# A change to a kernel

A Trainium2 kernel in raw Bass. Each change is traced through the code before it is run; then its result is given, and at the end why.

## The inputs

From the reference program:

~~~python
kernel_name = 'mk_vit_tower_d1_tok_img1024_r4_315dd4'
~~~

The reference program's inputs, by name, type and shape:

~~~text
x: float32 [32, 64, 64, 3]
L0_tok_weight: float32 [256, 768]
L0_attn_Wq: float32 [256, 1024]
L0_attn_Wk: float32 [256, 1024]
L0_attn_Wv: float32 [256, 1024]
L0_attn_Wo: float32 [1024, 256]
L0_attn_bo: float32 [256]
L0_ffn_gate_w: float32 [256, 8]
L0_ffn_gate_b: float32 [8]
L0_ffn_w1: float32 [8, 256, 512]
L0_ffn_b1: float32 [8, 512]
L0_ffn_w2: float32 [8, 256, 512]
L0_ffn_b2: float32 [8, 512]
L0_ffn_wg: float32 [8, 512, 512]
L0_ffn_bg: float32 [8, 512]
L0_ffn_w3: float32 [8, 512, 256]
L0_ffn_b3: float32 [8, 256]
~~~

## The kernel

This version passes the check below. Parts that the changes do not touch are left out, as marked.

~~~python
import concourse.bass as bass
from concourse import mybir
from contextlib import ExitStack
def vit_block_kernel(
    nc: bass.Bass,
    patches: bass.AP,
    tok_w: bass.AP,
    wq: bass.AP,
    wk: bass.AP,
    wv: bass.AP,
    wo: bass.AP,
    bo: bass.AP,
# ... lines 13 to 19 left out
):
# ... lines 21 to 28 left out
    P = 128
    TT, _, DC, _ = patches.shape
    TOK = TT * P
    H = tok_w.shape[1]
    HC = H // P
    INNER = wq.shape[1]
    DH = 64
    HEADS = INNER // DH
    IC = INNER // P
    SEQ = 16
    QUAD = 32
    NQ = P // QUAD
    E = gate_w.shape[1]
    TOPK = 2
    FC = ffn // P
    F = ffn
    EW = expert_w.shape[2]
    O_W1, O_W2, O_WG = 0, HC * F, 2 * HC * F
    O_B1 = O_WG + FC * F
    O_B2 = O_B1 + FC
    O_W3 = O_B2 + FC
    O_BG = O_W3 + FC * H
    OVER = (TOK * TOPK - 1) // P
    BLOCKS = E + OVER
    ITERS = BLOCKS + 1
    EXTRA = ITERS + 2 - E
    SCALE = 1.0 / ((1.0 / H ** 0.5) * (DC * P) ** 0.5)
    EPS = 1e-5
    BETA = 1.0 / DH ** 0.5
    MASKED = -3.0e38
    CONSTS = 21
    ctx = ExitStack()
    with ctx:
        def sb(name, shape, dt=f32):
            return ctx.enter_context(nc.sbuf_tensor(name, shape, dt))
        def sem(name):
            return ctx.enter_context(nc.semaphore(name))
# ... lines 66 to 74 stand in the diff
        ew = sb("ew", [P, 2, EW])
        b3_sb = sb("b3_sb", [P, 2, H])
        hbuf = sb("hbuf", [P, TT, H])
        nrm = sb("nrm", [P, TT, H])
        stats = sb("stats", [P, TT, 6])
        mv = sb("mv", [P, TT, 2])
        lnv = sb("lnv", [P, TT])
        rough = sb("rough", [P, TT])
        newton = sb("newton", [P, TT, 2])
        rstd = sb("rstd", [P, TT])
        nT = sb("nT", [P, HC, TOK])
# ... lines 86 to 95 left out
        ixf = sb("ixf", [P, TOPK, TT])
        iotai = sb("iotai", [P, P], i32)
        iota = sb("iota", [P, P])
        prowi = sb("prowi", [P, 1], i32)
        prow = sb("prow", [P, 2])
        pick = sb("pick", [P, TOPK, TT, E])
# ... lines 102 to 113 left out
        pickslot = sb("pickslot", [P, TOPK, TT, E])
        slotf = sb("slotf", [P, TOPK, TT])
        sloti = sb("sloti", [P, TOPK, TT], u32)
        jle = sb("jle", [P, EXTRA, E])
        etab = sb("etab", [P, E + EXTRA])
        etabi = sb("etabi", [P, E + EXTRA], i32)
        nbf = sb("nbf", [P, 1])
        nbi = sb("nbi", [P, 1], i32)
        gdiff = sb("gdiff", [P, TT])
        gth = sb("gth", [P, TT])
        prob = sb("prob", [P, TOPK, TT])
        rank = sb("rank", [P, TT, E])
# ... lines 126 to 148 stand in the diff
        p_x1, p_x2, p_gat, p_g, p_y = psA[:, 0, :], psA[:, 1, :], psB[:, 0, :], psB[:, 1, :], psC[:, 0, 0:H]
        x_loaded = [sem(f"x_loaded{t}") for t in range(TT)]
        tw_loaded, wv_loaded, wq_loaded, wk_loaded, wo_loaded, small_loaded = (
            sem(n) for n in ("tw_loaded", "wv_loaded", "wq_loaded", "wk_loaded", "wo_loaded", "small_loaded"))
        w12_loaded, wg_loaded, w3_loaded = ([sem(f"{n}{i}") for i in range(2)] for n in ("w12_loaded", "wg_loaded", "w3_loaded"))
        const_ready = sem("const_ready")
        tok_done, h_ready, stats_done, var_ready, ln_ready, rough_ready, newton_ready, rstd_ready, nrm_ready, nTp_done, nT_ready = (
            sem(n) for n in ("tok_done", "h_ready", "stats_done", "var_ready", "ln_ready", "rough_ready", "newton_ready", "rstd_ready", "nrm_ready", "nTp_done", "nT_ready"))
        v_done, v_evac, q_done, q_evac, k_done, k_evac = (
            sem(n) for n in ("v_done", "v_evac", "q_done", "q_evac", "k_done", "k_evac"))
        sc_done, sc_evac, mx_ready, sub_ready, exp_ready, rs_ready, rr_ready, p_ready, pT_ready = (
            sem(n) for n in ("sc_done", "sc_evac", "mx_ready", "sub_ready", "exp_ready", "rs_ready", "rr_ready", "p_ready", "pT_ready"))
        pv_done, o_ready, oTp_done, oT_ready, wo_done, hb_ready = (
            sem(n) for n in ("pv_done", "o_ready", "oTp_done", "oT_ready", "wo_done", "hb_ready"))
        lg_done, lg_ready, m8_ready, ix_ready, pick_ready, both_ready, absent_ready, cum_done, route, table_ready, slots_ready = (
# ... lines 164 to 175 stand in the diff
        rel_renewed = sem("rel_renewed")
        mix_ready, out_ready, out_stored = sem("mix_ready"), sem("out_ready"), sem("out_stored")
        block = ctx.enter_context(nc.Block())
        def fixed(b):
            return isinstance(b, int)
        def at_least(engine, signal, count):
            if not fixed(count) or count >= 1:
                engine.wait_ge(signal, count)
        def guarded(engine, n_blocks, block_no, stage, *args):
            if fixed(block_no) and block_no < E:
                if block_no >= 0:
                    stage(block_no, *args)
            else:
                with engine.If(n_blocks > block_no):
                    stage(block_no, *args)
        @block.sync
        def _(sp):
            sp.dma_start(tw_sb[:], tok_w.rearrange("(c p) h -> p c h", p=P)).then_inc(tw_loaded, 16)
            for t in range(TT):
                sp.dma_start(x_sb[:, t], patches[t]).then_inc(x_loaded[t], 16)
            sp.dma_start(wv_sb[:], wv.rearrange("(c p) n -> p c n", p=P)).then_inc(wv_loaded, 16)
            sp.dma_start(wq_sb[:], wq.rearrange("(c p) n -> p c n", p=P)).then_inc(wq_loaded, 16)
            sp.dma_start(wk_sb[:], wk.rearrange("(c p) n -> p c n", p=P)).then_inc(wk_loaded, 16)
            sp.dma_start(wo_sb[:], wo.rearrange("(c p) n -> p c n", p=P)).then_inc(wo_loaded, 16)
            def expert(b):
                return b if fixed(b) else sp.value_load(etabi[0:1, bass.ds(b, 1)], min_val=0, max_val=E - 1)
            def load(e, par, lo, hi, signal):
                sp.dma_start(ew[:, par, lo:hi], expert_w[bass.ds(e, 1), :, lo:hi].rearrange("e p n -> (e p) n")
                             ).then_inc(signal[par], 16)
            def load_w12(b, par):
                load(expert(b), par, 0, O_WG, w12_loaded)
            def load_wg(b, par):
                load(expert(b), par, O_WG, O_W3, wg_loaded)
            def load_w3(b, par):
                e = expert(b)
                load(e, par, O_W3, EW, w3_loaded)
                sp.dma_start(b3_sb[:, par], b3[bass.ds(e, 1), :].rearrange("e h -> (e h)").partition_broadcast(P)
                             ).then_inc(w3_loaded[par], 16)
            for b in range(2):
                load_w12(b, b)
# ... lines 216 to 229 stand in the diff
                sp.wait_ge(y_ready, b + 1)
                sp.dma_start(slot_rows[bass.ds(b * P, P), :], ysb[:, par]).then_inc(y_stored[par], 16)
            sp.wait_ge(rows_zeroed, 16)
            def turn(k, par, n_blocks=None):
                guarded(sp, n_blocks, k + 2, next_w12, par)
                if not fixed(k) or k >= 1:
                    guarded(sp, n_blocks, k + 1, next_wg, 1 - par)
                guarded(sp, n_blocks, k - 2, store_y, par)
                if not fixed(k) or k >= 2:
                    guarded(sp, n_blocks, k, next_w3, par)
            for k in range(4):
                turn(k, k % 2)
            sp.wait_ge(table_ready, 1)
            n_blocks = sp.value_load(nbi[0:1, 0:1], min_val=E, max_val=BLOCKS)
            with sp.Fori(2, ITERS // 2) as i:
                for par in range(2):
                    turn(2 * i + par, par, n_blocks)
            guarded(sp, n_blocks, BLOCKS - 1, store_y, (BLOCKS - 1) % 2)
            for t in range(TT):
                sp.wait_ge(out_ready, t + 1)
                sp.dma_start(out[t * P:(t + 1) * P, :], hbuf[:, t]).then_inc(out_stored, 16)
            sp.wait_ge(out_stored, 16 * TT)
        @block.gpsimd
        def _(pool):
# ... lines 254 to 258 left out
            nc.gpsimd.iota(iotai[:], pattern=[[1, P]], base=0, channel_multiplier=0).then_inc(const_ready, 1)
            nc.gpsimd.iota(prowi[:], pattern=[[0, 1]], base=0, channel_multiplier=1).then_inc(const_ready, 1)
# ... lines 261 to 270 left out
                pool.wait_ge(const_ready, 11 + q)
                nc.gpsimd.affine_select(out=m, in_=m, compare_op=ALU.is_ge, fill=MASKED, base=0,
                                        pattern=[[-1, QUAD]], channel_multiplier=1).then_inc(const_ready, 1)
            for q in range(NQ):
                m = mask[q * QUAD:(q + 1) * QUAD, 0:SEQ]
                pool.wait_ge(const_ready, 15 + q)
                nc.gpsimd.affine_select(out=m, in_=m, compare_op=ALU.is_gt, fill=MASKED, base=SEQ,
                                        pattern=[[0, SEQ]], channel_multiplier=-1).then_inc(const_ready, 1)
            pool.wait_ge(const_ready, 19)
# ... lines 280 to 300 stand in the diff
                guarded(pool, n_blocks, b, stored)
            pool.wait_ge(slots_ready, 1)
            for t in range(TT):
                for k in range(TOPK):
                    nc.gpsimd.indirect_dma_start(
                        out=ysel[:, k, t, :], out_offset=None, in_=slot_rows,
                        in_offset=bass.IndirectOffsetOnAxis(ap=sloti[:, k, t:t + 1], axis=0),
                        bounds_check=BLOCKS * P - 1, oob_is_err=True).then_inc(ysel_loaded[t], 16)
        @block.scalar
        def _(act):
# ... lines 311 to 314 left out
            act.dma_start(slot_rows[E * P:BLOCKS * P, :].rearrange("(b p) h -> p b h", p=P),
                          zrow[:].rearrange("p (a h) -> p a h", a=1).broadcast_to([P, OVER, H])).then_inc(rows_zeroed, 16)
            def deviation(n):
                t = n % TT
                act.wait_ge(var_ready, n + 1)
                nc.scalar.activation(lnv[:, t:t + 1], mv[:, t, 1:2], ACT.Ln, bias=eps_c[:]).then_inc(ln_ready, 1)
                act.wait_ge(ln_ready, n + 1)
                nc.scalar.activation(rough[:, t:t + 1], lnv[:, t:t + 1], ACT.Exp, scale=-0.5).then_inc(rough_ready, 1)
            def transposed_out(n, bank):
                act.wait_ge(nTp_done, n + 1)
                t = n % TT
                nc.scalar.activation(nT[:, :, t * P:(t + 1) * P], bank[:, t % 2, 0:HC * P].rearrange("p (c n) -> p c n", c=HC),
                                     ACT.Copy).then_inc(nT_ready, 1)
            for t in range(TT):
                act.wait_ge(tok_done, t + 1)
                nc.scalar.activation(hbuf[:, t], psA[:, t % 2, 0:H], ACT.Copy, scale=SCALE).then_inc(h_ready, 1)
                deviation(t)
            for t in range(TT):
                transposed_out(t, psB)
            for c in range(IC):
                act.wait_ge(q_done, c + 1)
                nc.scalar.activation(qT[:, c], psC[:, 2 * (c % 2), :], ACT.Copy, scale=BETA).then_inc(q_evac, 1)
            def exponentials(t):
                act.wait_ge(sub_ready, t + 1)
                nc.scalar.activation(sc[:, t % 2], sc[:, t % 2], ACT.Exp).then_inc(exp_ready, 1)
            def heads_out(t):
                act.wait_ge(pv_done, t + 1)
# ... lines 342 to 383 stand in the diff
            transposed_out(TT + 1, psA)
            transposed_out(TT + 2, psA)
            deviation(TT + 3)
# ... lines 387 to 395 stand in the diff
                at_least(act, z_ready, b)
# ... lines 397 to 431 stand in the diff
            with act.Fori(2, ITERS // 2) as i:
                for par in range(2):
                    turn(2 * i + par, par, n_blocks)
        @block.vector
        def _(dve):
            def layer_norm(n, source_ready, source_count):
                t = n % TT
                dve.wait_ge(source_ready, source_count)
                nc.vector.bn_stats(stats[:, t], hbuf[:, t]).then_inc(stats_done, 1)
                dve.wait_ge(stats_done, n + 1)
                nc.vector.bn_aggr(mv[:, t], stats[:, t]).then_inc(var_ready, 1)
            def layer_norm_end(n):
# ... lines 444 to 455 left out
                nc.vector.tensor_scalar(nrm[:, t], hbuf[:, t], mv[:, t, 0:1], rstd[:, t:t + 1], ALU.subtract, ALU.mult
                                        ).then_inc(nrm_ready, 1)
            def values_out(t):
                dve.wait_ge(v_done, t + 1)
                nc.vector.tensor_copy(v_sb[:, t], psC[:, 2 * (t % 2):2 * (t % 2) + 2, :].rearrange("p a n -> p (a n)")
# ... lines 461 to 470 left out
            nc.vector.tensor_scalar(sbase[:], iota[:, 0:E], float(P), None, ALU.mult).then_inc(route, 1)
            for c in range(IC):
                dve.wait_ge(k_done, c + 1)
                nc.vector.tensor_copy(kT[:, c], psC[:, 2 * (c % 2) + 1, :]).then_inc(k_evac, 1)
            def scores_out(t):
                b = t % 2
                dve.wait_ge(sc_done, t + 1)
                if t >= 2:
                    dve.wait_ge(pT_ready, t - 1)
                nc.vector.tensor_tensor(sc[:, b].rearrange("p (u c) k -> p u c k", u=2),
                                        psA[:, :, 0:IC * QUAD].rearrange("p u (c k) -> p u c k", c=IC),
                                        mask[:].rearrange("p (a b k) -> p a b k", a=1, b=1).broadcast_to([P, 2, IC, QUAD]),
# ... lines 483 to 486 left out
                nc.vector.tensor_tensor(sc[:, b], sc[:, b], mx[:, b].rearrange("p (h a) -> p h a", a=1).broadcast_to([P, HEADS, QUAD]),
                                        ALU.subtract).then_inc(sub_ready, 1)
            def probabilities(t):
# ... lines 490 to 498 left out
                if t >= 2:
                    dve.wait_ge(pv_done, t - 1)
                nc.vector.transpose(pT[:, b].rearrange("p h k -> p (h k)"), sc[:, b].rearrange("p h k -> p (h k)")
                                    ).then_inc(pT_ready, 1)
            def heads_transposed(t):
                dve.wait_ge(oTp_done, t + 1)
                nc.vector.tensor_copy(oT[:, :, t * P:(t + 1) * P].rearrange("p (a c) n -> p a c n", a=2),
                                      psB[:].rearrange("p a (c n) -> p a c n", n=P)).then_inc(oT_ready, 1)
            def hidden_out(t):
                dve.wait_ge(wo_done, t + 1)
                if t == 0:
# ... lines 510 to 532 stand in the diff
                dve.wait_ge(nh_ready, t + 1)
                nc.vector.tensor_tensor(nrm_parts[:, 1, t], nrm[:, t], nrm_parts[:, 0, t].bitcast(f32), ALU.subtract
                                        ).then_inc(nl_ready, 1)
            scores_out(0)
            values_out(2)
            probabilities(0)
# ... lines 539 to 549 stand in the diff
            scores_out(3)
            heads_transposed(1)
            probabilities(3)
            hidden_out(1)
            heads_transposed(2)
            layer_norm_end(TT + 1)
            norm_parts(1)
            hidden_out(2)
# ... lines 558 to 565 stand in the diff
                nc.vector.tensor_tensor(lg[:, t0:t1], psB[:, bank, 0:n * E].rearrange("p (t e) -> p t e", t=n),
                                        gb_sb[:].rearrange("p (a e) -> p a e", a=1).broadcast_to([P, n, E]), ALU.add
                                        ).then_inc(lg_ready, n)
                dve.wait_ge(lg_ready, t1)
                for t in range(t0, t1):
                    nc.vector.max(m8[:, t], lg[:, t]).then_inc(m8_ready, 1)
                for t in range(t0, t1):
                    dve.wait_ge(m8_ready, t + 1)
                    nc.vector.max_index(ix8[:, t], m8[:, t], lg[:, t]).then_inc(ix_ready, 1)
                dve.wait_ge(ix_ready, t1)
                nc.vector.tensor_copy(ixf[:, :, t0:t1], ix8[:, t0:t1, 0:TOPK].rearrange("p t k -> p k t")).then_inc(ixf_ready, n)
                dve.wait_ge(ixf_ready, t1)
                for k in range(TOPK):
                    nc.vector.tensor_tensor(pick[:, k, t0:t1], iota[:, 0:E].rearrange("p (a e) -> p a e", a=1).broadcast_to([P, n, E]),
                                            ixf[:, k, t0:t1].rearrange("p (t a) -> p t a", a=1).broadcast_to([P, n, E]),
                                            ALU.is_equal).then_inc(pick_ready, n)
                dve.wait_ge(pick_ready, TOPK * t1)
                nc.vector.tensor_tensor(both[:, t0:t1], pick[:, 0, t0:t1], pick[:, 1, t0:t1], ALU.add).then_inc(both_ready, n)
                dve.wait_ge(both_ready, t1)
                nc.vector.tensor_scalar(absent[:, t0:t1], both[:, t0:t1], -float(2 * TOK), float(2 * TOK), ALU.mult, ALU.add
# ... lines 586 to 598 left out
                return tile.rearrange("p (a e) -> p a e", a=1).broadcast_to([P, TT, E])
            def of_token(slots):
                for k in range(TOPK):
                    nc.vector.tensor_tensor(pickslot[:, k], pick[:, k], slots, ALU.mult).then_inc(route, 1)
                    chain[0] += 1
                dve.wait_ge(route, chain[0])
            dve.wait_ge(cum_done, 1)
            dve.wait_ge(absent_ready, TT)
# ... lines 607 to 647 stand in the diff
                if not fixed(b) or b >= 2:
# ... lines 649 to 661 stand in the diff
            step(nc.vector.tensor_copy(pos[:, TT], psC[:, 2, TT * E:(TT + 1) * E]))
            count = pos[:, TT]
            step(nc.vector.tensor_scalar(wk8[:, 0], count, float(P), None, ALU.is_gt))
            step(nc.vector.scalar_tensor_tensor(wk8[:, 1], count, float(2 * P), wk8[:, 0], ALU.is_gt, ALU.add))
            step(nc.vector.scalar_tensor_tensor(wk8[:, 2], count, float(3 * P), wk8[:, 1], ALU.is_gt, ALU.add))
            step(nc.vector.tensor_tensor_scan(cum[:], wk8[:, 2], zero8[:], 0.0, ALU.add, ALU.add))
            step(nc.vector.tensor_scalar(nbf[:], cum[:, E - 1:E], float(E), None, ALU.add))
            nc.vector.tensor_copy(nbi[:], nbf[:]).then_inc(route, 1)
            chain[0] += 1
            nc.vector.tensor_copy(etab[:, 0:E], iota[:, 0:E]).then_inc(route, 1)
            chain[0] += 1
            step(nc.vector.tensor_tensor(jle[:], cum[:].rearrange("p (a e) -> p a e", a=1).broadcast_to([P, EXTRA, E]),
                                         iota[:, 0:EXTRA].rearrange("p (j a) -> p j a", a=1).broadcast_to([P, EXTRA, E]), ALU.is_le))
# ... lines 675 to 677 left out
            step(nc.vector.tensor_tensor(obase[:], cum[:], wk8[:, 2], ALU.subtract))
            step(nc.vector.tensor_scalar(obase[:], obase[:], float(P), float((E - 1) * P), ALU.mult, ALU.add))
            step(nc.vector.tensor_tensor(obase[:], obase[:], sbase[:], ALU.subtract))
            step(nc.vector.tensor_scalar(over8[:], cumulated, float(P), None, ALU.is_ge))
            step(nc.vector.tensor_tensor(over8[:], over8[:], over_experts(obase[:]), ALU.mult))
            step(nc.vector.tensor_tensor(pos[:, 0:TT], cumulated, over_experts(sbase[:]), ALU.add))
            step(nc.vector.tensor_tensor(slot8[:], pos[:, 0:TT], over8[:], ALU.add))
            of_token(slot8[:])
            step(nc.vector.tensor_reduce(slotf[:], pickslot[:], AX.X, ALU.add))
# ... lines 687 to 696 stand in the diff
                    turn(2 * i + par, par, build_onehot, n_blocks)
            nc.vector.tensor_scalar(rel[:], slotf[:], -float(E * P), None, ALU.add).then_inc(rel_ready, 1)
# ... lines 699 to 705 stand in the diff
            nc.vector.tensor_scalar(prob[:, 1], gth[:], -0.5, 0.5, ALU.mult, ALU.add).then_inc(prob_step, 1)
            dve.wait_ge(prob_step, 3)
            for t in range(TT):
                dve.wait_ge(ysel_loaded[t], 16 * TOPK)
                nc.vector.scalar_tensor_tensor(hbuf[:, t], ysel[:, 0, t], prob[:, 0, t:t + 1], hbuf[:, t], ALU.mult, ALU.add
                                               ).then_inc(mix_ready, 1)
                dve.wait_ge(mix_ready, t + 1)
                nc.vector.scalar_tensor_tensor(hbuf[:, t], ysel[:, 1, t], prob[:, 1, t:t + 1], hbuf[:, t], ALU.mult, ALU.add
                                               ).then_inc(out_ready, 1)
        @block.tensor
        def _(pe):
            mm = nc.tensor.matmul
            pe.wait_ge(tw_loaded, 16)
            for t in range(TT):
# ... lines 720 to 722 left out
                for c in range(DC):
                    last = mm(psA[:, t % 2, 0:H], x_sb[:, t, c], tw_sb[:, c], start=(c == 0), stop=(c == DC - 1))
                last.then_inc(tok_done, 1)
            pe.wait_ge(const_ready, CONSTS)
            def transposes(n, bank):
# ... lines 728 to 731 left out
                for c in range(HC):
                    last = nc.tensor.transpose(bank[:, t % 2, c * P:(c + 1) * P], nrm[:, t, c * P:(c + 1) * P], ident[:])
                last.then_inc(nTp_done, 1)
            def values(t):
                pe.wait_ge(nT_ready, t + 1)
                if t >= 2:
                    pe.wait_ge(q_evac, IC - 3 + t)
                    pe.wait_ge(k_evac, IC - 3 + t)
                for a in range(2):
                    for c in range(HC):
                        last = mm(psC[:, 2 * (t % 2) + a, :], nT[:, c, t * P:(t + 1) * P],
                                  wv_sb[:, c, a * 512:(a + 1) * 512], start=(c == 0), stop=(c == HC - 1))
                last.then_inc(v_done, 1)
# ... lines 745 to 752 left out
            def project(c, w, bank, done, evacuated):
# ... lines 754 to 757 left out
                for a in range(HC):
                    last = mm(psC[:, bank, :], w[:, a, c * P:(c + 1) * P], nT[:, a, :], start=(a == 0), stop=(a == HC - 1))
                last.then_inc(done, 1)
            pe.wait_ge(wq_loaded, 16)
            pe.wait_ge(wk_loaded, 16)
            for c in range(IC):
                project(c, wq_sb, 2 * (c % 2), q_done, q_evac)
                project(c, wk_sb, 2 * (c % 2) + 1, k_done, k_evac)
            def scores(t):
                if t == 0:
                    pe.wait_ge(q_evac, IC)
                    pe.wait_ge(k_evac, IC)
                else:
                    pe.wait_ge(sc_evac, t)
                for c in range(IC):
                    for j in range(NQ):
                        tok = slice(t * P + j * QUAD, t * P + (j + 1) * QUAD)
                        for u in range(2):
                            last = mm(psA[j * QUAD:(j + 1) * QUAD, u, c * QUAD:(c + 1) * QUAD],
                                      qT[u * DH:(u + 1) * DH, c, tok], kT[u * DH:(u + 1) * DH, c, tok], start=True, stop=True)
                last.then_inc(sc_done, 1)
            def weigh_values(t):
# ... lines 780 to 784 left out
                for j in range(NQ):
                    quad = slice(j * QUAD, (j + 1) * QUAD)
                    for h in range(HEADS):
                        last = mm(psC[quad, 2 + h // IC, (h % IC) * DH:(h % IC + 1) * DH],
                                  pT[quad, t % 2, (h % 2) * IC + h // 2, :], v_sb[quad, t, h * DH:(h + 1) * DH],
                                  start=True, stop=True)
                last.then_inc(pv_done, 1)
            def transpose_heads(t):
# ... lines 793 to 795 left out
                for c in range(IC):
                    last = nc.tensor.transpose(psB[:, c // 4, (c % 4) * P:(c % 4 + 1) * P], o_tok[:, t % 2, c * P:(c + 1) * P], ident[:])
                last.then_inc(oTp_done, 1)
            def project_out(t):
# ... lines 800 to 802 left out
                for c in range(IC):
                    last = mm(psC[:, t % 2, 0:H], oT[:, c, t * P:(t + 1) * P], wo_sb[:, c], start=(c == 0), stop=(c == IC - 1))
                last.then_inc(wo_done, 1)
            def logits(t0, t1, bank):
                pe.wait_ge(nT_ready, TT + t1)
                for t in range(t0, t1):
                    for c in range(HC):
                        last = mm(psB[:, bank, (t - t0) * E:(t - t0 + 1) * E], nT[:, c, t * P:(t + 1) * P], gw_sb[:, c],
                                  start=(c == 0), stop=(c == HC - 1))
                last.then_inc(lg_done, 1)
# ... lines 813 to 834 left out
            project_out(3)
            transposes(TT + 2, psA)
            logits(0, TT - 1, 0)
            transposes(TT + 3, psA)
            logits(TT - 1, TT, 1)
            for t in range(TT + 1):
                pe.wait_ge(both_ready, min(t + 1, TT))
                for a in range(min(t + 1, TT)):
# ... lines 843 to 899 stand in the diff
            n_blocks = pe.value_load(nbi[0:1, 0:1], min_val=E, max_val=BLOCKS)
            with pe.Fori(2, ITERS // 2) as i:
                for par in range(2):
                    turn(2 * i + par, par, n_blocks)
            guarded(pe, n_blocks, BLOCKS - 1, down, (BLOCKS - 1) % 2)
def kernel(**inputs):
    import numpy as _np
    import concourse.bacc as _bacc
    from concourse import mybir as _mybir
    from concourse.bass_utils import run_bass_kernel_spmd as _run
    P, PATCH = 128, 16
# ... lines 911 to 934 left out
    for name, a in laid.items():
        a = _np.ascontiguousarray(a)
        arrays[f"in_{name}"] = a
        args.append(nc.dram_tensor(f"in_{name}", a.shape, _mybir.dt.from_np(a.dtype), kind="ExternalInput").ap())
    blocks = e + (2 * tokens - 1) // P
    args.append(nc.dram_tensor("slot_rows", (blocks * P, h), _mybir.dt.float32, kind="Internal").ap())
    args.append(nc.dram_tensor("out_0", (tokens, h), _mybir.dt.float32, kind="ExternalOutput").ap())
# ... lines 942 to 944 left out
~~~

## The check

Each version is built for the chip and then run in the instruction-level simulator with its race detector on. The run must end, and the outputs must be finite and agree with the reference within bounds. A version can fail by a data race, a semaphore race, a deadlock, NaN or inf, wrong values, a read of memory that it has not written, or a refusal by the build. The simulator fills memory that was never written with NaN and refuses most reads of bytes that still belong to an earlier tile.

## Change 1, to the kernel above

~~~diff
--- before.py
+++ after.py
@@ -66,9 +66,18 @@
         early = sb("early", [P, DC * (TOK + H)])
         x_sb = early[:, 0:DC * TOK].rearrange("p (t c n) -> p t c n", t=TT, c=DC)
         tw_sb = early[:, DC * TOK:DC * (TOK + H)].rearrange("p (c h) -> p c h", c=DC)
-        x2s, z, s = (early[:, a * F:(a + 1) * F].rearrange("p (c n) -> p c n", c=FC) for a in range(3))
+        x2s, zT, sT = (early[:, a * F:(a + 1) * F].rearrange("p (c n) -> p c n", c=FC) for a in range(3))
         o_tok = early[:, 0:2 * INNER].rearrange("p (a n) -> p a n", a=2)
         ysb = early[:, 3 * F:3 * F + 2 * H].rearrange("p (a h) -> p a h", a=2)
+        wq_sb = sb("wq_sb", [P, HC, INNER])
+        wk_sb = sb("wk_sb", [P, HC, INNER])
+        wv_sb = sb("wv_sb", [P, HC, INNER])
+        wo_sb = sb("wo_sb", [P, IC, H])
+        qT = sb("qT", [P, IC, TOK])
+        kT = sb("kT", [P, IC, TOK])
+        v_sb = sb("v_sb", [P, TT, INNER])
+        oT = sb("oT", [P, IC, TOK])
+        ysel = qT[:, 0:TOPK * TT * H // TOK, :].rearrange("p a n -> p (a n)").rearrange("p (k t h) -> p k t h", k=TOPK, t=TT)
         bo_sb = sb("bo_sb", [P, H])
         gw_sb = sb("gw_sb", [P, HC, E])
         gb_sb = sb("gb_sb", [P, E])
@@ -126,23 +135,10 @@
         rank_b = sb("rank_b", [P, 2, TT])
         nrm_parts = sb("nrm_parts", [P, 2, TT, H], f32r)
         rel = sb("rel", [P, TOPK, TT])
-        onehot = sb("onehot", [P, 2, TT, P], f32r)
+        onehot = sb("onehot", [P, TT, 2 * P], f32r)
         eps_c = sb("eps_c", [P, 1])
         zrow = sb("zrow", [P, H])
-        xT = sb("xT", [P, 2, 2, HC, P], f32r)
-        zT = sb("zT", [P, 2, 2, FC, P], f32r)
-        W = HC * INNER
-        with nc.sbuf_tensor("attention", [P, 12, W], f32) as attention:
-            (wq_sb, wk_sb, wv_sb), wo_sb = ([attention[:, a].rearrange("p (c n) -> p c n", c=HC) for a in range(3)],
-                                            attention[:, 3].rearrange("p (c n) -> p c n", c=IC))
-            qT, kT, oT = (attention[:, a:a + 2].rearrange("p a (c n) -> p (a c) n", n=TOK) for a in (4, 6, 10))
-            v_sb = attention[:, 8:10].rearrange("p a (t n) -> p (a t) n", n=INNER)
-        parts = sb("parts", [P, 11, W], f32r)
-        ysel = sb("ysel", [P, TOPK, TT, H])
-        sT = parts[:, 3, 0:4 * F].rearrange("p (b a c n) -> p b a c n", b=2, a=2, c=FC)
-        w12_parts = [(parts[:, 0, 0:2 * HC * F], parts[:, 1, 0:2 * HC * F]), (parts[:, 6, 0:2 * HC * F], parts[:, 7, 0:2 * HC * F])]
-        wg_parts = [(parts[:, 2, 0:FC * F], parts[:, 4, 0:FC * F]), (parts[:, 8, 0:FC * F], parts[:, 9, 0:FC * F])]
-        w3_parts = [(parts[:, a, 0:FC * H], parts[:, a, FC * H:2 * FC * H]) for a in (5, 10)]
+        xT = sb("xT", [P, HC, 2 * P])
         psA = ctx.enter_context(nc.psum_tensor("psA", [P, 2, 512], f32))
         psB = ctx.enter_context(nc.psum_tensor("psB", [P, 2, 512], f32))
         psC = ctx.enter_context(nc.psum_tensor("psC", [P, 4, 512], f32))
@@ -164,12 +160,10 @@
             sem(n) for n in ("lg_done", "lg_ready", "m8_ready", "ix_ready", "pick_ready", "both_ready", "absent_ready", "cum_done", "route", "table_ready", "slots_ready"))
         prob_step, gth_ready = sem("prob_step"), sem("gth_ready")
         h1_ready, ixf_ready = sem("h1_ready"), sem("ixf_ready")
-        rel_ready, hot_part, hot_ready, gat_done, xT_ready, up_done, x2_ready, z_ready, zh_ready, zl_ready = (
-            sem(n) for n in ("rel_ready", "hot_part", "hot_ready", "gat_done", "xT_ready", "up_done", "x2_ready", "z_ready", "zh_ready", "zl_ready"))
-        g_done, s_ready, sh_ready, sl_ready, y_done, y_ready, rank_ready, nh_ready, nl_ready = (
-            sem(n) for n in ("g_done", "s_ready", "sh_ready", "sl_ready", "y_done", "y_ready", "rank_ready", "nh_ready", "nl_ready"))
-        w12h_ready, w12l_ready, wgh_ready, wgl_ready, w3h_ready, w3l_ready = (
-            sem(n) for n in ("w12h_ready", "w12l_ready", "wgh_ready", "wgl_ready", "w3h_ready", "w3l_ready"))
+        rel_ready, hot_part, hot_ready, gat_done, xT_ready, up_done, x2_ready, z_ready = (
+            sem(n) for n in ("rel_ready", "hot_part", "hot_ready", "gat_done", "xT_ready", "up_done", "x2_ready", "z_ready"))
+        g_done, s_ready, y_done, y_ready, rank_ready, nh_ready, nl_ready = (
+            sem(n) for n in ("g_done", "s_ready", "y_done", "y_ready", "rank_ready", "nh_ready", "nl_ready"))
         y_stored = [sem(f"y_stored{i}") for i in range(2)]
         ysel_loaded = [sem(f"ysel_loaded{i}") for i in range(TT)]
         rows_zeroed = sem("rows_zeroed")
@@ -216,14 +210,12 @@
                 load_wg(b, b)
                 load_w3(b, b)
             def next_w12(b, par):
-                sp.wait_ge(w12l_ready, 2 * b - 2)
+                sp.wait_ge(up_done, b - 1)
                 load_w12(b, par)
             def next_wg(b, par):
-                sp.wait_ge(wgl_ready, b - 1)
-                sp.wait_ge(z_ready, b - 1)
+                sp.wait_ge(g_done, b - 1)
                 load_wg(b, par)
             def next_w3(b, par):
-                sp.wait_ge(w3l_ready, b - 1)
                 sp.wait_ge(y_ready, b - 1)
                 load_w3(b, par)
             def store_y(b, par):
@@ -280,21 +272,8 @@
             nc.gpsimd.tensor_copy(iota[:], iotai[:]).then_inc(const_ready, 1)
             pool.wait_ge(const_ready, 20)
             nc.gpsimd.tensor_copy(prow[:, 0:1], prowi[:]).then_inc(const_ready, 1)
-            def wg_low(b, par):
-                pool.wait_ge(wgh_ready, b + 1)
-                if fixed(b) and b < 2:
-                    pool.wait_ge(*((sc_done, TT) if b == 0 else (pv_done, TT)))
-                else:
-                    pool.wait_ge(g_done, b - 1)
-                nc.gpsimd.tensor_tensor(wg_parts[par][1], ew[:, par, O_WG:O_B1], wg_parts[par][0].bitcast(f32), ALU.subtract
-                                        ).then_inc(wgl_ready, 1)
-            for b in range(4):
-                wg_low(b, b % 2)
             pool.wait_ge(table_ready, 1)
             n_blocks = pool.value_load(nbi[0:1, 0:1], min_val=E, max_val=BLOCKS)
-            with pool.Fori(2, ITERS // 2) as i:
-                for par in range(2):
-                    guarded(pool, n_blocks, 2 * i + par, wg_low, par)
             def stored(b):
                 pool.wait_ge(y_stored[b % 2], 16 * (b // 2 + 1))
             for b in range(E - 2, BLOCKS):
@@ -342,42 +321,15 @@
                 if t >= 2:
                     act.wait_ge(oTp_done, t - 1)
                 nc.scalar.activation(o_tok[:, t % 2].rearrange("p (a n) -> p a n", a=2), psC[:, 2:4, :], ACT.Copy).then_inc(o_ready, 1)
-            def w12_high(b, par, half):
-                act.wait_ge(w12_loaded[par], 8 * (b - par) + 16)
-                if fixed(b) and b < 2:
-                    act.wait_ge(*((q_done, IC) if b == 0 else (sc_done, TT)))
-                else:
-                    act.wait_ge(up_done, b - 1)
-                at = slice(half * HC * F, (half + 1) * HC * F)
-                nc.scalar.activation(w12_parts[par][0][:, at], ew[:, par, at], ACT.Copy).then_inc(w12h_ready, 1)
-            def wg_high(b, par):
-                act.wait_ge(wg_loaded[par], 8 * (b - par) + 16)
-                if fixed(b) and b < 2:
-                    act.wait_ge(*((v_done, TT) if b == 0 else (pv_done, TT)))
-                else:
-                    act.wait_ge(g_done, b - 1)
-                nc.scalar.activation(wg_parts[par][0], ew[:, par, O_WG:O_B1], ACT.Copy).then_inc(wgh_ready, 1)
-            def w3_high(b, par):
-                act.wait_ge(w3_loaded[par], 16 * (b - par) + 32)
-                if fixed(b) and b < 2:
-                    act.wait_ge(*((sc_done, TT) if b == 0 else (wo_done, TT)))
-                else:
-                    act.wait_ge(y_done, b - 1)
-                nc.scalar.activation(w3_parts[par][0], ew[:, par, O_W3:O_BG], ACT.Copy).then_inc(w3h_ready, 1)
-            w12_high(0, 0, 0)
-            w12_high(0, 0, 1)
             exponentials(0)
             exponentials(1)
             heads_out(0)
-            wg_high(0, 0)
             exponentials(2)
             heads_out(1)
             deviation(TT)
             exponentials(3)
             heads_out(2)
             deviation(TT + 1)
-            w12_high(1, 1, 0)
-            w12_high(1, 1, 1)
             heads_out(3)
             deviation(TT + 2)
             transposed_out(TT, psA)
@@ -387,9 +339,9 @@
             transposed_out(TT + 3, psA)
             act.wait_ge(prob_step, 1)
             nc.scalar.activation(gth[:], gdiff[:], ACT.Tanh, scale=0.5).then_inc(gth_ready, 1)
-            def x_out(b, par):
-                act.wait_ge(gat_done, b + 1)
-                nc.scalar.activation(xT[:, par].rearrange("p a c n -> p (a c n)"), p_gat, ACT.Copy).then_inc(xT_ready, 1)
+            def x_out(b):
+                act.wait_ge(gat_done, b // 2 + 1)
+                nc.scalar.activation(xT[:].rearrange("p c n -> p (c n)"), p_gat, ACT.Copy).then_inc(xT_ready, 1)
             def x2_out(b, par):
                 act.wait_ge(up_done, b + 1)
                 act.wait_ge(wg_loaded[par], 8 * (b - par) + 16)
@@ -397,35 +349,20 @@
                 for c in range(FC):
                     nc.scalar.activation(x2s[:, c], p_x2[:, c * P:(c + 1) * P], ACT.Identity, bias=ew[:, par, O_B2 + c:O_B2 + c + 1]
                                          ).then_inc(x2_ready, 1)
-            def z_high(b, par):
-                act.wait_ge(z_ready, b + 1)
-                at_least(act, g_done, b - 1)
-                nc.scalar.activation(zT[:, par, 0], z, ACT.Copy).then_inc(zh_ready, 1)
             def silu(b, par):
                 act.wait_ge(g_done, b + 1)
                 act.wait_ge(w3_loaded[par], 16 * (b - par) + 32)
-                at_least(act, sl_ready, b)
+                at_least(act, y_done, b)
                 for c in range(FC):
-                    nc.scalar.activation(s[:, c], p_g[:, c * P:(c + 1) * P], ACT.Silu, bias=ew[:, par, O_BG + c:O_BG + c + 1]
+                    nc.scalar.activation(sT[:, c], p_g[:, c * P:(c + 1) * P], ACT.Silu, bias=ew[:, par, O_BG + c:O_BG + c + 1]
                                          ).then_inc(s_ready, 1)
-                act.wait_ge(s_ready, FC * (b + 1))
-                at_least(act, y_done, b - 1)
-                nc.scalar.activation(sT[:, par, 0], s, ACT.Copy).then_inc(sh_ready, 1)
             def turn(k, par, n_blocks=None):
-                guarded(act, n_blocks, k + 1, w12_high, 1 - par, 0)
                 guarded(act, n_blocks, k, x2_out, par)
-                guarded(act, n_blocks, k + 1, x_out, 1 - par)
-                guarded(act, n_blocks, k + 1, w12_high, 1 - par, 1)
-                guarded(act, n_blocks, k, z_high, par)
-                if not fixed(k) or k >= 1:
-                    guarded(act, n_blocks, k, wg_high, par)
+                if par == 1:
+                    guarded(act, n_blocks, k + 1, x_out)
                 guarded(act, n_blocks, k - 1, silu, 1 - par)
-                guarded(act, n_blocks, k - 1, w3_high, 1 - par)
-            x_out(0, 0)
-            x2_out(0, 0)
-            x_out(1, 1)
-            z_high(0, 0)
-            for k in range(1, 4):
+            x_out(0)
+            for k in range(4):
                 turn(k, k % 2)
             act.wait_ge(table_ready, 1)
             n_blocks = act.value_load(nbi[0:1, 0:1], min_val=E, max_val=BLOCKS)
@@ -510,23 +447,6 @@
                     dve.wait_ge(hb_ready, TT)
                 nc.vector.tensor_tensor(hbuf[:, t], psC[:, t % 2, 0:H], hbuf[:, t], ALU.add).then_inc(h1_ready, 1)
                 layer_norm(TT + t, h1_ready, t + 1)
-            def w12_low(b, par, half):
-                dve.wait_ge(w12h_ready, 2 * b + half + 1)
-                if fixed(b) and b < 2:
-                    dve.wait_ge(*((k_done, IC) if b == 0 else (sc_done, TT)))
-                else:
-                    dve.wait_ge(up_done, b - 1)
-                at = slice(half * HC * F, (half + 1) * HC * F)
-                nc.vector.tensor_tensor(w12_parts[par][1][:, at], ew[:, par, at], w12_parts[par][0][:, at].bitcast(f32), ALU.subtract
-                                        ).then_inc(w12l_ready, 1)
-            def w3_low(b, par):
-                dve.wait_ge(w3h_ready, b + 1)
-                if fixed(b) and b < 2:
-                    dve.wait_ge(*((sc_done, TT) if b == 0 else (wo_done, TT)))
-                else:
-                    dve.wait_ge(y_done, b - 1)
-                nc.vector.tensor_tensor(w3_parts[par][1], ew[:, par, O_W3:O_BG], w3_parts[par][0].bitcast(f32), ALU.subtract
-                                        ).then_inc(w3l_ready, 1)
             def norm_parts(t):
                 dve.wait_ge(nrm_ready, TT + t + 1)
                 nc.vector.tensor_copy(nrm_parts[:, 0, t], nrm[:, t]).then_inc(nh_ready, 1)
@@ -539,11 +459,9 @@
             scores_out(1)
             values_out(3)
             probabilities(1)
-            w12_low(0, 0, 0)
             scores_out(2)
             heads_transposed(0)
             probabilities(2)
-            w12_low(0, 0, 1)
             hidden_out(0)
             layer_norm_end(TT)
             norm_parts(0)
@@ -558,8 +476,6 @@
             heads_transposed(3)
             layer_norm_end(TT + 2)
             norm_parts(2)
-            w12_low(1, 1, 0)
-            w12_low(1, 1, 1)
             def choose(t0, t1, bank, done):
                 n = t1 - t0
                 dve.wait_ge(lg_done, done)
@@ -607,41 +523,32 @@
             nc.vector.tensor_tensor(rank[:], cumulated, absent[:], ALU.add).then_inc(rank_ready, 1)
             def build_onehot(b, par):
                 dve.wait_ge(rank_ready, 1)
-                at_least(dve, gat_done, b - 1)
+                at_least(dve, gat_done, b // 2)
                 nc.vector.tensor_copy(rank_b[:, par], rank[:, :, bass.ds(b, 1)].rearrange("p t a -> p (t a)")).then_inc(rel_ready, 1)
                 dve.wait_ge(rel_ready, b + 1)
                 for t in range(TT):
-                    nc.vector.tensor_scalar(onehot[:, par, t], iota[:], rank_b[:, par, t:t + 1], None, ALU.is_equal
+                    nc.vector.tensor_scalar(onehot[:, t, par * P:(par + 1) * P], iota[:], rank_b[:, par, t:t + 1], None, ALU.is_equal
                                             ).then_inc(hot_ready, 1)
             def build_over_onehot(b, par):
                 dve.wait_ge(rel_ready, b + 1)
-                dve.wait_ge(gat_done, b - 1)
+                dve.wait_ge(gat_done, b // 2)
                 for t in range(TT):
-                    nc.vector.tensor_scalar(onehot[:, par, t], iota[:], rel[:, 0, t:t + 1], None, ALU.is_equal
+                    nc.vector.tensor_scalar(onehot[:, t, par * P:(par + 1) * P], iota[:], rel[:, 0, t:t + 1], None, ALU.is_equal
                                             ).then_inc(hot_part, 1)
                 for t in range(TT):
                     dve.wait_ge(hot_part, TT * (b - E) + t + 1)
-                    nc.vector.scalar_tensor_tensor(onehot[:, par, t], iota[:], rel[:, 1, t:t + 1], onehot[:, par, t].bitcast(f32),
+                    nc.vector.scalar_tensor_tensor(onehot[:, t, par * P:(par + 1) * P], iota[:], rel[:, 1, t:t + 1], onehot[:, t, par * P:(par + 1) * P].bitcast(f32),
                                                    ALU.is_equal, ALU.add).then_inc(hot_ready, 1)
                 dve.wait_ge(hot_ready, TT * (b + 1))
                 nc.vector.tensor_scalar(rel[:], rel[:], -float(P), None, ALU.add).then_inc(rel_ready, 1)
             def gated(b, par):
                 dve.wait_ge(up_done, b + 1)
-                at_least(dve, zh_ready, b)
-                at_least(dve, zl_ready, b)
+                at_least(dve, g_done, b)
                 for c in range(FC):
                     dve.wait_ge(x2_ready, FC * b + c + 1)
-                    multiplied = nc.vector.scalar_tensor_tensor(z[:, c], p_x1[:, c * P:(c + 1) * P], ew[:, par, O_B1 + c:O_B1 + c + 1],
+                    multiplied = nc.vector.scalar_tensor_tensor(zT[:, c], p_x1[:, c * P:(c + 1) * P], ew[:, par, O_B1 + c:O_B1 + c + 1],
                                                                 x2s[:, c], ALU.add, ALU.mult)
                 multiplied.then_inc(z_ready, 1)
-            def z_low(b, par):
-                dve.wait_ge(zh_ready, b + 1)
-                at_least(dve, g_done, b - 1)
-                nc.vector.tensor_tensor(zT[:, par, 1], z, zT[:, par, 0].bitcast(f32), ALU.subtract).then_inc(zl_ready, 1)
-            def s_low(b, par):
-                dve.wait_ge(sh_ready, b + 1)
-                at_least(dve, y_done, b - 1)
-                nc.vector.tensor_tensor(sT[:, par, 1], s, sT[:, par, 0].bitcast(f32), ALU.subtract).then_inc(sl_ready, 1)
             def y_out(b, par):
                 dve.wait_ge(y_done, b + 1)
                 dve.wait_ge(w3_loaded[par], 16 * (b - par) + 32)
@@ -649,13 +556,10 @@
                     dve.wait_ge(y_stored[par], 8 * (b - par))
                 nc.vector.tensor_tensor(ysb[:, par], p_y, b3_sb[:, par], ALU.add).then_inc(y_ready, 1)
             def turn(k, par, onehots, n_blocks=None):
-                guarded(dve, n_blocks, k - 2, s_low, par)
-                guarded(dve, n_blocks, k + 2, onehots, par)
-                guarded(dve, n_blocks, k + 1, w12_low, 1 - par, 0)
                 guarded(dve, n_blocks, k, gated, par)
-                guarded(dve, n_blocks, k + 1, w12_low, 1 - par, 1)
-                guarded(dve, n_blocks, k, z_low, par)
-                guarded(dve, n_blocks, k - 1, w3_low, 1 - par)
+                if par == 1:
+                    for u in range(2):
+                        guarded(dve, n_blocks, k + 1, lambda b: onehots(b + u, u))
                 guarded(dve, n_blocks, k - 2, y_out, par)
             build_onehot(0, 0)
             build_onehot(1, 1)
@@ -687,10 +591,7 @@
             nc.vector.tensor_copy(sloti[:], slotf[:]).then_inc(slots_ready, 1)
             nc.vector.tensor_tensor(gdiff[:], m8[:, :, 0], m8[:, :, 1], ALU.subtract).then_inc(prob_step, 1)
             n_blocks = dve.value_load(nbi[0:1, 0:1], min_val=E, max_val=BLOCKS)
-            build_onehot(2, 0)
-            gated(0, 0)
-            z_low(0, 0)
-            for k in range(1, 4):
+            for k in range(4):
                 turn(k, k % 2, build_onehot)
             with dve.Fori(2, E // 2 - 1) as i:
                 for par in range(2):
@@ -699,7 +600,6 @@
             with dve.Fori(E // 2 - 1, ITERS // 2) as i:
                 for par in range(2):
                     turn(2 * i + par, par, build_over_onehot, n_blocks)
-            guarded(dve, n_blocks, BLOCKS - 1, s_low, (BLOCKS - 1) % 2)
             guarded(dve, n_blocks, BLOCKS - 1, y_out, (BLOCKS - 1) % 2)
             dve.wait_ge(gth_ready, 1)
             nc.vector.tensor_scalar(prob[:, 0], gth[:], 0.5, 0.5, ALU.mult, ALU.add).then_inc(prob_step, 1)
@@ -843,57 +743,51 @@
                     last = mm(psC[:, 2, t * E:(t + 1) * E], tri[:] if a == t else ones[:], both[:, a],
                               start=(a == 0), stop=(a == min(t, TT - 1)))
             last.then_inc(cum_done, 1)
-            PARTS = ((0, 0), (1, 0), (0, 1))
-            def gather(b, par):
-                pe.wait_ge(hot_ready, TT * (b + 1))
+            def gather(b):
+                pe.wait_ge(hot_ready, TT * (b + 2))
                 if fixed(b) and b == 0:
                     pe.wait_ge(nl_ready, TT)
-                at_least(pe, xT_ready, b)
-                for part in range(2):
-                    for c in range(HC):
-                        at = (part * HC + c) * P
+                at_least(pe, xT_ready, b // 2)
+                for c in range(HC):
+                    for part in range(2):
                         for t in range(TT):
-                            last = mm(p_gat[:, at:at + P], nrm_parts[:, part, t, c * P:(c + 1) * P], onehot[:, par, t],
-                                      start=(t == 0), stop=(t == TT - 1))
+                            last = mm(p_gat[:, c * 2 * P:(c + 1) * 2 * P], nrm_parts[:, part, t, c * P:(c + 1) * P], onehot[:, t],
+                                      start=(part == 0 and t == 0), stop=(part == 1 and t == TT - 1))
                 last.then_inc(gat_done, 1)
             def up(b, par):
-                pe.wait_ge(xT_ready, b + 1)
-                pe.wait_ge(w12l_ready, 2 * b + 2)
+                pe.wait_ge(xT_ready, (b - par) // 2 + 1)
+                pe.wait_ge(w12_loaded[par], 8 * (b - par) + 16)
                 at_least(pe, z_ready, b)
                 for bank, matrix in ((p_x2, O_W2), (p_x1, O_W1)):
                     for f in range(FC):
-                        for n, (w, x) in enumerate(PARTS):
-                            for c in range(HC):
-                                at = matrix + c * F + f * P
-                                last = mm(bank[:, f * P:(f + 1) * P], w12_parts[par][w][:, at:at + P], xT[:, par, x, c],
-                                          start=(n == 0 and c == 0), stop=(n == 2 and c == HC - 1))
+                        for c in range(HC):
+                            at = matrix + c * F + f * P
+                            last = mm(bank[:, f * P:(f + 1) * P], ew[:, par, at:at + P], xT[:, c, par * P:(par + 1) * P],
+                                      start=(c == 0), stop=(c == HC - 1))
                 last.then_inc(up_done, 1)
             def gate(b, par):
-                pe.wait_ge(zl_ready, b + 1)
-                pe.wait_ge(wgl_ready, b + 1)
+                pe.wait_ge(z_ready, b + 1)
+                pe.wait_ge(wg_loaded[par], 8 * (b - par) + 16)
                 at_least(pe, s_ready, FC * b)
                 for g in range(FC):
-                    for n, (w, x) in enumerate(PARTS):
-                        for c in range(FC):
-                            at = c * F + g * P
-                            last = mm(p_g[:, g * P:(g + 1) * P], wg_parts[par][w][:, at:at + P], zT[:, par, x, c],
-                                      start=(n == 0 and c == 0), stop=(n == 2 and c == FC - 1))
+                    for c in range(FC):
+                        at = O_WG + c * F + g * P
+                        last = mm(p_g[:, g * P:(g + 1) * P], ew[:, par, at:at + P], zT[:, c], start=(c == 0), stop=(c == FC - 1))
                 last.then_inc(g_done, 1)
             def down(b, par):
-                pe.wait_ge(sl_ready, b + 1)
-                pe.wait_ge(w3l_ready, b + 1)
+                pe.wait_ge(s_ready, FC * (b + 1))
+                pe.wait_ge(w3_loaded[par], 16 * (b - par) + 32)
                 at_least(pe, y_ready, b)
-                for n, (w, x) in enumerate(PARTS):
-                    for c in range(FC):
-                        last = mm(p_y, sT[:, par, x, c], w3_parts[par][w][:, c * H:(c + 1) * H],
-                                  start=(n == 0 and c == 0), stop=(n == 2 and c == FC - 1))
+                for c in range(FC):
+                    last = mm(p_y, sT[:, c], ew[:, par, O_W3 + c * H:O_W3 + (c + 1) * H], start=(c == 0), stop=(c == FC - 1))
                 last.then_inc(y_done, 1)
             def turn(k, par, n_blocks=None):
                 guarded(pe, n_blocks, k, up, par)
-                guarded(pe, n_blocks, k + 1, gather, 1 - par)
+                guarded(pe, n_blocks, k - 2, down, par)
+                if par == 1:
+                    guarded(pe, n_blocks, k + 1, gather)
                 guarded(pe, n_blocks, k - 1, gate, 1 - par)
-                guarded(pe, n_blocks, k - 2, down, par)
-            gather(0, 0)
+            gather(0)
             for k in range(4):
                 turn(k, k % 2)
             pe.wait_ge(table_ready, 1)
~~~

### Trace

1. The diff, hunk by hunk.
   - Buffers: `z`, `s` become `zT`, `sT`, slices of `early`. The weights, `qT`, `kT`, `v_sb`, `oT` become plain tensors, and `ysel` becomes a view of `qT`. `parts`, the old `xT`/`zT` pairs and `attention` go.
   - `onehot` becomes `[P, TT, 2 * P]` and `xT` becomes `[P, HC, 2 * P]`; each holds a pair of blocks, single-buffered.
   - Semaphores `zh/zl/sh/sl` and `w12h..w3l` go.
   - SP: `next_w12`, `next_wg`, `next_w3` wait on `up_done`, `g_done`, `y_ready`.
   - Pool: `wg_low` and its loop go.
   - ACT: the `*_high` helpers go; `x_out` runs once per pair; `turn` is reordered.
   - DVE: the `*_low` helpers go; one-hots are built in pairs at `par == 1`, after `gated`; the prologue `build_onehot(2, 0)` goes.
   - PE: `gather` per pair (psB bank 0); `up`, `gate`, `down` read `ew` directly; `turn` is reordered to up, down, gather, gate.

2. Sizes. `values` writes two halves of 512, so INNER = 1024 and IC = 8. `project_out(3)` and `transposes(TT + 3, psA)` fit TT = 4, so TOK = 512. Four x 128 columns of `p_gat` held the old high and low halves, giving HC = 2 and H = 256. `ysel` takes 2*4*256//512 = 4 of the 8 rows of `qT`, so the view fits. Space: the old overlap of `attention` (12 x 8 KiB) with `parts` is replaced by 32 KiB of weights plus 64 KiB of `qT`, `kT`, `v_sb`, `oT`. `xT` shrinks to 2 KiB and the separate `zT` and `ysel` go, so the total does not grow.

3. Is `ysel` over `qT` safe? `scores` reads `qT`; the indirect DMAs into `ysel` follow `slots_ready` and the `y_stored` waits, all downstream of attention on PE and DVE. It closes there. `o_tok` overlaps `x2s`: `x2_out(0)` waits `up_done`, and PE issues `up(0)` after its head transposes. The Trainium skill says matmuls complete in program order, so that closes too.

4. Weight reloads. `next_w12(b)` waits `up_done >= b - 1`, meaning `up(b-2)` has finished with that parity. `next_wg(b)` waits `g_done >= b - 1`; `gate(b-2)` waited `z_ready >= b - 1`, so the bias reads of `gated` and `x2_out` are past. `next_w3(b)` waits `y_ready >= b - 1`, which follows `down`, `silu` and the read of `b3_sb`. Counts for b = 2, par 0: `8 * 2 + 16` = 32, the second load. All right.

5. PSUM groups in `gather`: for each c, `start=(part == 0 and t == 0)` and `stop=(part == 1 and t == TT - 1)`. Group c = 0 ends before group c = 1 clears bits of the same bank, so its data survive. The Trainium skill states that a clear touches bits, not data. `up` and `gate` have the same sequential shape.

6. One-hot overwrite. `build_onehot(b)` waits `gat_done >= b // 2`: for b = 2 or 3 that is 1, so gather of pair 0 has ended. Good for the single buffer. `xT` overwrite: `x_out(k + 1)` stands after `x2_out(k)` on ACT, whose `up_done >= k + 1` covers both `up` calls of the pair. Good.

7. First trips, PE. Question: does every wait in the new order get its increment? PE issues `gather(0)`, needing `hot_ready >= TT*2` = 8. DVE's prologue `build_onehot(0, 0)` and `build_onehot(1, 1)` give 8. `gat_done` = 1, ACT's `x_out(0)` gives `xT_ready` = 1, `up(0)` gives `up_done` = 1. Turn 0 holds no `down` (-2), no `gather` (par 0) and no `gate` (-1).
   - ACT turn 0: `x2_out(0)` runs, `x2_ready` = FC.
   - DVE turn 0: `gated(0)`: `up_done >= 1`, `at_least(dve, g_done, 0)` emits no wait; `z_ready` = 1.

8. Turn 1. PE: `up(1)` waits `xT_ready >= (1-1)//2+1` = 1, `z_ready >= 1`; it runs and `up_done` = 2. `down` for -1 is skipped. Then `if par == 1: guarded(pe, n_blocks, k + 1, gather)` issues `gather(2)`, with `pe.wait_ge(hot_ready, TT * (b + 2))` = 16. Only after it stands `guarded(pe, n_blocks, k - 1, gate, 1 - par)`, that is `gate(0)`.
   - DVE turn 1: first `gated(1)`, which waits `up_done >= 2` (met) and `at_least(dve, g_done, b)` = `g_done >= 1`. The next lines are `guarded(dve, n_blocks, k + 1, lambda b: onehots(b + u, u))`, building one-hots 2 and 3.

9. Who can raise `g_done` to 1? Only `last.then_inc(g_done, 1)` in `gate(0)`, behind `gather(2)` on PE. Who can raise `hot_ready` from 8 to 16? Only `build_onehot` and `build_over_onehot` on DVE; the next calls are behind `gated(1)`. The old prologue call `build_onehot(2, 0)` is gone, and alone it would have given only 12. So PE waits for DVE's one-hots, DVE waits for PE's `gate(0)`, and each stands behind its own wait in program order.

10. Could a guard skip any part? In `guarded`, block 2 is fixed and below E, so `stage` runs with no condition; likewise `gated` with block 1 and `gate` with block 0. The lambda is called at once, so `u` is right, but the calls still stand after `gated(1)`. Nothing on ACT or SP increments `hot_ready` or `g_done`. Turn 1 lies in `for k in range(4)`, before any runtime loop.

11. Remaining places, briefly. `silu(0)` on ACT in turn 1 waits `g_done >= 1` and hangs too, as does SP's `next_wg(2)`. For the last trip, `build_over_onehot(15)` would only pair with block 14 and its count `TT * 16` agrees with `gather(14)`; it is never reached.

12. Ranking. No race, bad operand or space fault appears in the traced lines before turn 1. The cycle `gather(2)` -> one-hots 2 and 3 -> `gated(1)` -> `gate(0)` -> `gather(2)` is closed on every schedule and with every input. The run is expected to stop there with PE on `hot_ready` and DVE on `g_done`: a deadlock.

Verdict before the run: it deadlocks (chance of passing: 3 in 100).

### Result

The version deadlocked.

~~~text
DeadlockException: Deadlock detected!
simulate(): machine quiescent with 6 timeline(s) still parked — deadlock:
  Core 0: DVE waits for PE, PE waits for DVE.
  The program has branches, so an instruction said to be still to come may never run.
  Core 0: DVE is stuck at I-1063 (EventSemaphore, just before kernel.py:549): g_done (Sem172) is 0 and must be >= 1. PE I-2250 (Matmult, kernel.py:775) would add 1, but comes 33 instructions after I-2216, where PE is stuck; 4 more instructions would add to it.
  Core 0: PE is stuck at I-2216 (EventSemaphore, just before kernel.py:754): hot_ready (Sem166) is 8 and must be >= 16. DVE I-1075 (TensorScalarPtr, kernel.py:530) would add 1, but comes 7 instructions after I-1063, where DVE is stuck; 31 more instructions would add to it.
  Core 0: ACT is stuck at I-564 (Activation, kernel.py:344): gat_done (Sem167) is 1 and must be >= 2. PE I-2232 (Matmult, kernel.py:754) would add 1, but comes 16 instructions after I-2216, where PE is stuck; 2 more instructions would add to it.
  Core 0: SP is stuck at I-75 (DMACopy, kernel.py:197): g_done (Sem172) is 0 and must be >= 1. PE I-2250 (Matmult, kernel.py:775) would add 1, but comes 33 instructions after I-2216, where PE is stuck; 4 more instructions would add to it.
  Core 0: PL is stuck at I-388 (EventSemaphore, just after kernel.py:276): y_stored0 (Sem179) is 0 and must be >= 64. SP I-81 (DMACopy, kernel.py:223) would add 16, but comes 3 instructions after I-75, where SP is stuck; 2 more instructions would add to it.
~~~

## Trying a fix

Steps 8 and 9 found this fault: DVE at `gated(1)` lacks `g_done` 1, and PE at `gather(2)` has `hot_ready` 8 of 16. ACT, SP and Pool only follow. Building the pair before `gated` supplies 16 and keeps PE's new order.

~~~diff
--- before.py
+++ after.py
@@ -557,8 +557,8 @@
                 nc.vector.tensor_tensor(ysb[:, par], p_y, b3_sb[:, par], ALU.add).then_inc(y_ready, 1)
             def turn(k, par, onehots, n_blocks=None):
-                guarded(dve, n_blocks, k, gated, par)
                 if par == 1:
                     for u in range(2):
                         guarded(dve, n_blocks, k + 1, lambda b: onehots(b + u, u))
+                guarded(dve, n_blocks, k, gated, par)
                 guarded(dve, n_blocks, k - 2, y_out, par)
             build_onehot(0, 0)
~~~

In turn 1 the one-hots for 2 and 3 need only `gat_done` 1, already given by `gather(0)`. Then `gather(2)` and `gate(0)` follow, and `gated(1)` gets `g_done` 1. Later odd turns have the same shape, and no count or buffer changes. The remaining risk is a fault beyond turn 1 that the deadlock hid, such as a runtime-loop count or the space shared by `ysel` and `qT`; the waits traced there agree. Chance of passing: 86 in 100.

The patched version passed the check.

The pass confirms that the cycle is gone and that the reload, space and last-trip lines show no fault in this check; it was not run on a chip. The blocks from E on run only as far as `n_blocks` asks, and its value is not printed, so the pass does not show that the last of them ran. The patch cures the order and keeps the change. It gives up starting `gated(k)` ahead of the one-hots in odd turns. The forecast's "need only `gat_done` 1" is too narrow: `build_onehot` also waits on `rank_ready` and `rel_ready`, both raised earlier on DVE. No other printed place needs mending.

## Why change 1 failed

The deciding rule comes from the code: each stream meets its waits in order, so an increment cannot release a wait on another engine if it stands behind a wait that needs that engine's later work.

Before the change, DVE built the one-hots for `k + 2` ahead of `gated(k)`, `gather` needed those of its own block only, and `gated` waited on `zh_ready` and `zl_ready` instead of `g_done`. The hang page of the Trainium skill lists unsatisfiable semaphore waits as a cause, so a chip would hang too (not run).

The trace in hindsight. The verdict before the run was right, and steps 8 and 9 decided it. Step 10 holds as well: no guard skips the cycle.

Step 11 is false in "`silu(0)` on ACT in turn 1 waits `g_done >= 1` and hangs too". ACT turn 1 issues `x2_out(1)`, `x_out(2)`, then `silu(0)`. It parks at `x_out(2)`, which needs `gat_done >= 2 // 2 + 1` = 2, so `silu(0)` is never reached. The SP half of that sentence holds.

The deadlocked version was built, so its tensors fit, but its run stopped before most of the reloads, the writes to `ysel` and the last trips, and did not test those findings. The patched version leaves those lines as they were and passes, which agrees with them for the inputs of the check.

To carry over. When a change moves stages or changes what they wait for, list for each engine the turns in issue order, the first ones above all, and check that no increment that a wait cannot do without stands behind a second wait that can be released only after the first wait has been passed.
